# A change to a kernel

A Trainium2 kernel in raw Bass. Each change is traced through the code before it is run; then its result is given, and at the end why.

## The inputs

From the reference program:

~~~python
kernel_name = 'mk_macaron_d1_jaxref_r8_61f9f3'
~~~

The reference program's inputs, by name, type and shape:

~~~text
L0_attn_hidden_states: float32 [16, 256, 256]
L0_attn_W_in: float32 [256, 1064]
L0_attn_conv_w: float32 [544, 4]
L0_attn_conv_b: float32 [544]
L0_attn_A_log: float32 [8]
L0_attn_D_skip: float32 [8]
L0_attn_dt_bias: float32 [8]
L0_attn_norm_w: float32 [512]
L0_attn_W_out: float32 [512, 256]
L0_ffn_Wg: float32 [2, 256]
L0_ffn_W0a: float32 [512, 256]
L0_ffn_b0a: float32 [512]
L0_ffn_W0b: float32 [256, 512]
L0_ffn_b0b: float32 [256]
L0_ffn_W1a: float32 [512, 256]
L0_ffn_b1a: float32 [512]
L0_ffn_W1b: float32 [256, 512]
L0_ffn_b1b: float32 [256]
~~~

## The kernel

This version passes the check below. Parts that the changes do not touch are left out, as marked.

~~~python
from contextlib import ExitStack
import concourse.bass as bass
from concourse import mybir
F32 = mybir.dt.float32
F32R = mybir.dt.float32r
ALU = mybir.AluOpType
ACT = mybir.ActivationFunctionType
P = 128
BATCH, SEQ, D = 16, 256, 256
TOKENS = BATCH * SEQ
BLOCK = 512
NBLK = TOKENS // BLOCK
TPB = BLOCK // P
SPB = BLOCK // SEQ
NTILE = TOKENS // P
KD = D // P
FF = 512
NEXP = 2
HT = NEXP * FF // P
DI = 512
NQ = DI // P
NH, HD = 8, 64
NS = 16
TAPS = 4
EPS = 1e-5
W_X, W_G, W_BC, W_DT, W_COLS = 0, DI, 2 * DI, 2 * DI + P, 2 * DI + P + NH
C_ROW = 32
(Q_WG, Q_B0, Q_CW, Q_CB, Q_DS, Q_NW, Q_DTB, Q_AL, Q_END) = (
    0, KD * 2, KD * 2 + HT, KD * 2 + HT + 5 * TAPS, KD * 2 + HT + 5 * TAPS + 5,
    KD * 2 + HT + 5 * TAPS + 5 + NQ, KD * 2 + HT + 5 * TAPS + 5 + 2 * NQ,
    KD * 2 + HT + 5 * TAPS + 5 + 2 * NQ + NH, KD * 2 + HT + 5 * TAPS + 5 + 2 * NQ + 2 * NH)
K_ID, K_TRI, K_SUF, K_MASK, K_NF, K_END = 0, 4 * P, 5 * P, 6 * P, 10 * P, 10 * P + 1
A_LOW, A_HIGH = 60.0, 28.7
FAST = 200.0
def macaron(nc, x, wa, wb, win, wout, params, consts, bout, out):
    ctx = ExitStack()
    with ctx:
        def sb(name, cols, dt=F32):
            return ctx.enter_context(nc.sbuf_tensor(name, [P, cols], dt))
        def sem(name):
            return ctx.enter_context(nc.semaphore(name))
        X = sb("X", NTILE * D)[:, :].rearrange("p (n d) -> p n d", d=D)
        wa_hi = sb("wa_hi", KD * HT * P, F32R)[:, :].rearrange("p (k n) -> p k n", k=KD)
        wa_lo = sb("wa_lo", KD * HT * P, F32R)[:, :].rearrange("p (k n) -> p k n", k=KD)
        wb_hi = sb("wb_hi", HT * D, F32R)[:, :].rearrange("p (k n) -> p k n", k=HT)
        wb_lo = sb("wb_lo", HT * D, F32R)[:, :].rearrange("p (k n) -> p k n", k=HT)
        wi_hi = sb("wi_hi", KD * W_COLS, F32R)[:, :].rearrange("p (k n) -> p k n", k=KD)
        wi_lo = sb("wi_lo", KD * W_COLS, F32R)[:, :].rearrange("p (k n) -> p k n", k=KD)
        wo_hi = sb("wo_hi", NQ * D, F32R)[:, :].rearrange("p (k n) -> p k n", k=NQ)
        wo_lo = sb("wo_lo", NQ * D, F32R)[:, :].rearrange("p (k n) -> p k n", k=NQ)
        wg_hi = sb("wg_hi", KD * 2, F32R)[:, :].rearrange("p (k n) -> p k n", k=KD)
        wg_lo = sb("wg_lo", KD * 2, F32R)[:, :].rearrange("p (k n) -> p k n", k=KD)
        prm = sb("prm", Q_END)
        cst = sb("cst", K_END)
        ident4 = cst[:, K_ID:K_ID + 4 * P]
        ident = cst[:, K_ID:K_ID + P]
        bo = sb("bo", 2 * D)
        xn = sb("xn", TPB * D)[:, :].rearrange("p (n d) -> p n d", d=D)
        xt_hi = sb("xt_hi", KD * BLOCK, F32R)[:, :].rearrange("p (k n) -> p k n", k=KD)
        xt_lo = sb("xt_lo", KD * BLOCK, F32R)[:, :].rearrange("p (k n) -> p k n", k=KD)
        n_wa, n_wb, n_wi, n_wo = KD * HT * P, HT * D, KD * W_COLS, NQ * D
        stage = sb("stage", n_wa + n_wb + n_wi + n_wo)
        st_wa = stage[:, 0:n_wa]
        st_wb = stage[:, n_wa:n_wa + n_wb]
        st_wi = stage[:, n_wa + n_wb:n_wa + n_wb + n_wi]
        st_wo = stage[:, n_wa + n_wb + n_wi:n_wa + n_wb + n_wi + n_wo]
# ... lines 67 to 79 left out
        rstd = sb("rstd", TPB)
# ... lines 81 to 88 left out
        DEC = sb("DEC", 4 * NTILE * NH)
# ... lines 90 to 109 left out
        with nc.sbuf_tensor("hid_hi", [P, HT * BLOCK], F32R) as hh, nc.sbuf_tensor("hid_lo", [P, HT * BLOCK], F32R) as hl:
            hid_hi = hh[:, :].rearrange("p (k n) -> p k n", k=HT)
            hid_lo = hl[:, :].rearrange("p (k n) -> p k n", k=HT)
        y_hi = [sb(f"y_hi{n}", BLOCK, F32R)[:, :] for n in range(2)]
        y_lo = [sb(f"y_lo{n}", BLOCK, F32R)[:, :] for n in range(2)]
        M = [M0, sb("M1", NH * P)]
        yg = [yg0, sb("yg1", BLOCK)]
        sq = [sq0, sb("sq1", BLOCK)]
# ... lines 118 to 122 left out
        bank = [ctx.enter_context(nc.psum_tensor(f"bank{n}", [P, 512], F32)) for n in range(8)]
        ring, l2p, l1p = bank[0:2], bank[2:4], bank[4:6]
        gatep, dtp = bank[6], bank[7]
        decp, pxp, hp, yp, op = bank[2:4], bank[4], bank[5], bank[6], bank[7]
        s_prm, s_cst, s_bo, s_wa, s_wb, s_wi, s_wo, s_out = (
            sem(n) for n in ("params_in", "consts_in", "biases_in", "wa_in", "wb_in", "wi_in", "wo_in", "stored"))
        s_x = [sem(f"x_in{n}") for n in range(NBLK)]
        w_scaled, w_hi, w_lo = sem("w_scaled"), sem("w_hi"), sem("w_lo")
        s_const, bias_half = sem("const_set"), sem("bias_half")
        def Phase(name, events):
            return {e: sem(f"{name}_{e}") for e in events}
# ... lines 134 to 137 left out
        fa = Phase("ffn1", ffn_events)
        fb = Phase("ffn2", ffn_events)
        def dve_stats(v, f, s, blk, mvs, wait):
            wait()
            for t in range(TPB):
                ins = v.bn_stats(st6[:, t, :], X[:, blk * TPB + t, :])
            ins.then_inc(f["bn"], 1)
            v.wait_ge(f["bn"], s + 1)
            v.memset(veps[:, :], EPS)
            for t in range(TPB):
                ins = v.bn_aggr(mvs[:, t, :], st6[:, t, :])
            ins.then_inc(f["mv"], 1)
            v.wait_ge(f["mv"], s + 1)
            v.tensor_tensor(veps[:, :], veps[:, :], mvs[:, :, 1], ALU.add).then_inc(f["stats"], 1)
        def pool_rstd(g, f, s, dst):
            g.wait_ge(f["stats"], s + 1)
            g.tensor_tensor(dst, veps[:, :], mhalf[:, :], ALU.pow).then_inc(f["rstd"], 1)
        def dve_apply(v, f, s, blk, mean, rs, first):
            v.wait_ge(f["rstd"], s + 1)
            if not first:
                v.wait_ge(f["xt"], 2 * s)
            for t in range(TPB):
                ins = v.tensor_scalar(xn[:, t, :], X[:, blk * TPB + t, :], mean(t), rs(t),
                                      ALU.subtract, ALU.mult)
            ins.then_inc(f["xn"], 1)
        def pe_turn(pe, f, s, first):
            pe.wait_ge(f["xn"], s + 1)
            for k in range(KD):
                if not first:
                    pe.wait_ge(f["xlo"], 2 * s - 1 + k)
                for t in range(TPB):
                    ins = pe.transpose(ring[k][:, t * P:(t + 1) * P], xn[:, t, k * P:(k + 1) * P], ident)
                ins.then_inc(f["xt"], 1)
        def act_hi(a, f, s):
            for k in range(KD):
                a.wait_ge(f["xt"], 2 * s + k + 1)
                a.activation(xt_hi[:, k, :], ring[k][:, :], ACT.Copy).then_inc(f["xhi"], 1)
        def dve_lo(v, f, s):
            for k in range(KD):
                v.wait_ge(f["xhi"], 2 * s + k + 1)
                v.tensor_tensor(xt_lo[:, k, :], ring[k][:, :], xt_hi[:, k, :].bitcast(F32),
                                ALU.subtract).then_inc(f["xlo"], 1)
        def product(pe, dst, lhs, rhs, ks):
            ks = list(ks)
            for n, k in enumerate(ks):
                pe.matmul(dst, lhs(0, k), rhs(0, k), start=(n == 0), stop=False)
                pe.matmul(dst, lhs(0, k), rhs(1, k), start=False, stop=False)
                ins = pe.matmul(dst, lhs(1, k), rhs(0, k), start=False, stop=(n == len(ks) - 1))
            return ins
        xt = (xt_hi, xt_lo)
        wa2, wb2, wi2, wo2, wg2 = (wa_hi, wa_lo), (wb_hi, wb_lo), (wi_hi, wi_lo), (wo_hi, wo_lo), (wg_hi, wg_lo)
        hid2, y2 = (hid_hi, hid_lo), (y_hi, y_lo)
        def own(dt, i):
            return 2 * i - 1 if dt else i
        def pe_ffn(pe, f, i, dt, first, last):
            s = 0 if first else own(dt, i)
            pe.wait_ge(f["xlo"], 2 * s + 2)
            if not first:
                pe.wait_ge(f["gate_read"], i)
            for t in range(TPB):
                ins = product(pe, gatep[:, 2 * t:2 * t + 2], lambda a, k: xt[a][:, k, t * P:(t + 1) * P],
                              lambda a, k: wg2[a][:, k, :], range(KD))
            ins.then_inc(f["gate"], 1)
            for m in range(HT):
                if not (first and m < 2):
                    pe.wait_ge(f["act"], i * HT + m - 1)
                ins = product(pe, l1p[m % 2][:, :], lambda a, k: wa2[a][:, k, m * P:(m + 1) * P],
                              lambda a, k: xt[a][:, k, :], range(KD))
                ins.then_inc(f["l1"], 1)
            if dt and not first:
                pe_turn(pe, f, 2 * i, False)
            for t in range(TPB):
                if not (first and t < 2):
                    pe.wait_ge(f["comb"], i * TPB + t - 1)
                for e in range(NEXP):
                    if t == 0:
                        pe.wait_ge(f["hlo"], i * HT + 4 * e + 4)
                    ins = product(pe, l2p[t % 2][:, e * D:(e + 1) * D],
                                  lambda a, k: hid2[a][:, k, t * P:(t + 1) * P],
                                  lambda a, k: wb2[a][:, k, :], range(4 * e, 4 * e + 4))
                ins.then_inc(f["l2"], 1)
                if t == 0:
                    if dt and not first:
                        pe_dt(pe, f, 2 * i, i - 1)
                    if not last:
                        pe_turn(pe, f, own(dt, i + 1), False)
        def pe_dt(pe, f, s, b, first=False):
            pe.wait_ge(f["xlo"], 2 * s + 2)
            if not first:
                pe.wait_ge(f["dt_read"], b)
            for t in range(TPB):
                ins = product(pe, dtp[:, NH * t:NH * (t + 1)], lambda a, k: xt[a][:, k, t * P:(t + 1) * P],
                              lambda a, k: wi2[a][:, k, W_DT:W_DT + NH], range(KD))
            ins.then_inc(f["dt"], 1)
        def act_ffn(a, f, i, dt, first, last):
            for m in range(HT):
                n = i * HT + m
                a.wait_ge(f["l1"], n + 1)
                if not (first and m < 2):
                    a.wait_ge(f["hlo"], n - 1)
                func = ACT.Gelu if m < HT // NEXP else ACT.Relu
                a.activation(hid[m % 2], l1p[m % 2][:, :], func, bias=prm[:, Q_B0 + m:Q_B0 + m + 1]).then_inc(f["act"], 1)
                a.wait_ge(f["act"], n + 1)
                a.activation(hid_hi[:, m, :], hid[m % 2], ACT.Copy).then_inc(f["hhi"], 1)
            if dt and not first:
                act_hi(a, f, 2 * i)
                a.wait_ge(f["dt"], i)
            if not last:
                act_hi(a, f, own(dt, i + 1))
        def dve_ffn(v, f, i, dt, first, last):
            v.wait_ge(f["gate"], i + 1)
            v.tensor_copy(logit, gatep[:, 0:2 * TPB].rearrange("p (n d) -> p n d", d=2)).then_inc(f["gate_read"], 1)
            v.wait_ge(f["gate_read"], i + 1)
            v.tensor_tensor(sel[:, :], logit[:, :, 0], logit[:, :, 1], ALU.is_ge).then_inc(f["picked"], 1)
            v.wait_ge(f["picked"], i + 1)
            if not first:
                v.wait_ge(f["xb"], i * TPB)
            v.tensor_scalar(m0h[:, :], sel[:, :], 0.5, None, ALU.mult)
            v.tensor_scalar(m1h[:, :], sel[:, :], -0.5, 0.5, ALU.mult, ALU.add).then_inc(f["masks"], 1)
            def lo(m):
                v.wait_ge(f["hhi"], i * HT + m + 1)
                v.tensor_tensor(hid_lo[:, m, :], hid[m % 2], hid_hi[:, m, :].bitcast(F32),
                                ALU.subtract).then_inc(f["hlo"], 1)
            def combine(t):
                n = i * TPB + t
                v.wait_ge(f["l2"], n + 1)
                v.wait_ge(f["xb"], n + 1)
                v.scalar_tensor_tensor(out=part[:, t % 2, :], in0=l2p[t % 2][:, 0:D], scalar=m0h[:, t:t + 1],
                                       in1=xb[:, t, :], op0=ALU.mult, op1=ALU.add).then_inc(f["half"], 1)
                v.wait_ge(f["half"], n + 1)
                v.scalar_tensor_tensor(out=X[:, i * TPB + t, :], in0=l2p[t % 2][:, D:2 * D], scalar=m1h[:, t:t + 1],
                                       in1=part[:, t % 2, :], op0=ALU.mult, op1=ALU.add).then_inc(f["comb"], 1)
            for m in range(0, 2):
                lo(m)
            if dt and not first:
                dve_stats_mixer(v, f, i)
            for m in range(2, 4):
                lo(m)
            if dt and not first:
                dve_apply_mixer(v, f, 2 * i, i - 1)
            if not last:
                dve_stats_own(v, f, own(dt, i + 1), i + 1)
            for m in range(4, 8):
                lo(m)
            if dt and not first:
                dve_lo(v, f, 2 * i)
            if not last:
                dve_apply_own(v, f, own(dt, i + 1), i + 1)
            combine(0)
            if dt and not first:
                dve_dt_read(v, f, i - 1)
            if not last:
                dve_lo(v, f, own(dt, i + 1))
            for t in range(1, TPB):
                combine(t)
        def dve_stats_own(v, f, s, blk, first=False):
            def there():
                if f is fa:
                    if isinstance(blk, int):
                        v.wait_ge(s_x[blk], 16)
                    else:
                        for n in range(NBLK):
                            v.wait_ge(s_x[n], 16)
                else:
                    v.wait_ge(mx["fin"], NTILE)
            dve_stats(v, f, s, blk, mv, there)
        def dve_apply_own(v, f, s, blk, first=False):
            dve_apply(v, f, s, blk, lambda t: mv[:, t, 0:1], lambda t: rstd[:, t:t + 1], first)
        def dve_stats_mixer(v, f, i, s=None):
            b = i - 1
            dve_stats(v, f, 2 * i if s is None else s, b, mvm,
                      lambda: v.wait_ge(f["comb"], i * TPB))
            v.tensor_copy(mv2[:, bass.ds(b * TPB, TPB), :], mvm[:, :, :]).then_inc(f["mvkept"], 1)
        def dve_apply_mixer(v, f, s, b, first=False):
            v.wait_ge(f["mvkept"], b + 1)
            dve_apply(v, f, s, b, lambda t: mv2[:, b * TPB + t, 0:1],
                      lambda t: rstd2[:, bass.ds(b * TPB + t, 1)], first)
        def dve_dt_read(v, f, b):
            v.wait_ge(f["dt"], b + 1)
            v.tensor_copy(dt_raw[:, bass.ds(b * TPB * NH, TPB * NH)], dtp[:, 0:TPB * NH]).then_inc(f["dt_read"], 1)
        def pool_ffn(g, f, i, dt, first, last):
            if dt and not first:
                pool_rstd(g, f, 2 * i, rstd2[:, bass.ds((i - 1) * TPB, TPB)])
            if not last:
                pool_rstd(g, f, own(dt, i + 1), rstd[:, :])
            g.wait_ge(f["masks"], i + 1)
            for t in range(TPB):
                n = i * TPB + t
                if not first:
                    g.wait_ge(f["comb"], n - TPB + 1)
                if not (first and t == 0):
                    g.wait_ge(f["xb"], n)
                g.tensor_tensor(xb[:, t, :], X[:, i * TPB + t, :], bo[:, D:2 * D], ALU.add)
                g.tensor_scalar(bsel, bo[:, 0:D], m0h[:, t:t + 1], None, ALU.mult).then_inc(f["xb0"], 1)
                g.wait_ge(f["xb0"], n + 1)
                g.tensor_tensor(xb[:, t, :], xb[:, t, :], bsel, ALU.add).then_inc(f["xb"], 1)
        def blocks(eng, step):
            step(0, True, False)
            with eng.Fori(1, NBLK - 1) as i:
                step(i, False, False)
            step(NBLK - 1, False, True)
        mx = Phase("mix", ("xn", "xhi",
            "full0", "full1", "free0", "free1", "dec", "tap", "silu", "bcsilu", "xd", "bwcp", "px", "xdt", "decp",
            "scan", "mm0", "mm1", "hp", "hst", "yp", "ysum", "yg", "sq", "ssq0", "ssq", "yhi", "ylo", "op", "yv", "yr",
            "fin"))
        full, free, mm = (mx["full0"], mx["full1"]), (mx["free0"], mx["free1"]), (mx["mm0"], mx["mm1"])
        SLOTS = ["T0", "T1", "BC", "x0", "x1", "x2", "x3", "S", "BCT", "g0", "g1", "CPT", "g2", "g3"]
        CONVS = ["BC", "x0", "x1", "x2", "x3"]
        PER = len(SLOTS) // 2
        def slot(i, what):
            j = SLOTS.index(what)
            return j % 2, i * PER + j // 2
        def fill(pe, sl, first=False):
# ... lines 351 to 354 left out
        def filled(eng, sl):
            b, n = sl
            eng.wait_ge(full[b], n + 1)
            return ring[b], free[b]
        def emptied(eng, sl):
            b, n = sl
            eng.wait_ge(free[b], n + 1)
        def pe_inproj(pe, sl, col, first=False):
# ... lines 363 to 365 left out
        def pe_turn_mix(pe, i, first):
            pe.wait_ge(mx["xn"], i + 1)
            for k in range(KD):
                dst, done = fill(pe, slot(i, f"T{k}"), first)
                for t in range(TPB):
                    ins = pe.transpose(dst[:, t * P:(t + 1) * P], xn[:, t, k * P:(k + 1) * P], ident)
                ins.then_inc(done, 1)
        def pe_conv_in(pe, i, n):
            if n == 0:
                for k in range(KD):
                    emptied(pe, slot(i, f"T{k}"))
            pe_inproj(pe, slot(i, CONVS[n]), W_X + (n - 1) * P if n else W_BC)
# ... lines 378 to 423 left out
        def pe_out(pe, n, b, first=False):
            if not first:
                pe.wait_ge(mx["fin"], n)
            pe.wait_ge(mx["ssq"], n + 1)
            pe.matmul(op[:, D:D + 1], ssq[b][:, :], ones[:, :], start=True, stop=True)
            pe.wait_ge(mx["ylo"], n + 1)
            product(pe, op[:, 0:D], lambda a, k: y2[a][b][:, k * P:(k + 1) * P],
                    lambda a, k: wo2[a][:, k, :], range(NQ)).then_inc(mx["op"], 1)
        def pe_mix(pe, i, first, last):
# ... lines 433 to 470 left out
                    pe_out(pe, n0 + c - 1, (c - 1) % 2, first and c == 1)
                if c == 0 and not last:
                    pe_conv_in(pe, i + 1, 0)
            if last:
                pe_out(pe, n0 + TPB - 1, 1)
        def conv_rows(n):
            return slice(0, C_ROW + NS) if n == 0 else slice(0, P)
        def tap_count(i, n, back):
            return i * 5 * 3 + (n // 2 * 6 + (back - 1) * 2 + n % 2 + 1 if n < 4 else 12 + back)
        def act_raw(a, i, n, first):
            src, done = filled(a, slot(i, CONVS[n]))
            r = conv_rows(n)
            if not first:
                if n == 0:
                    a.wait_ge(mx["bcsilu"], i)
                else:
                    a.wait_ge(mx["silu"], (i - 1) * NQ + n)
            cw = Q_CW + n * TAPS
            a.activation(raw[n][r, :], src[r, :], ACT.Copy)
            a.activation(acc[n][r, :], src[r, :], ACT.Identity, bias=prm[r, Q_CB + n:Q_CB + n + 1],
                         scale=prm[r, cw + 3:cw + 4]).then_inc(done, 1)
        def dve_tap(v, i, n, back):
            if back == 1:
                emptied(v, slot(i, CONVS[n]))
            else:
                v.wait_ge(mx["tap"], tap_count(i, n, back - 1))
            r = conv_rows(n)
            rows = raw[n][r, :].rearrange("p (s t) -> p s t", s=SPB)
            accs = acc[n][r, :].rearrange("p (s t) -> p s t", s=SPB)
            w = Q_CW + n * TAPS + 3 - back
            v.scalar_tensor_tensor(out=accs[:, :, back:], in0=rows[:, :, 0:SEQ - back], scalar=prm[r, w:w + 1],
                                   in1=accs[:, :, back:], op0=ALU.mult, op1=ALU.add).then_inc(mx["tap"], 1)
        def act_silu_bc(a, i, first):
            a.wait_ge(mx["tap"], tap_count(i, 0, 3))
            if not first:
                b, n = slot(i - 1, "BCT")
                a.wait_ge(full[b], n + 1)
            a.activation(bt[0:NS, :], acc[0][0:NS, :], ACT.Silu)
            a.activation(ct[0:NS, :], acc[0][C_ROW:C_ROW + NS, :], ACT.Silu).then_inc(mx["bcsilu"], 1)
        def act_silu_x(a, i, q, first):
            a.wait_ge(mx["tap"], tap_count(i, 1 + q, 3))
            if not first:
                if q == 0:
                    a.wait_ge(mx["px"], i * TPB)
                a.wait_ge(mx["xd"], (i - 1) * NQ + q + 1)
            a.activation(xs[:, q, :], acc[1 + q], ACT.Silu).then_inc(mx["silu"], 1)
# ... lines 517 to 530 left out
        def act_out(a, i, c, first):
            n = i * TPB + c
            if not (first and c < 2):
                a.wait_ge(mx["ssq"], n - 1)
            a.wait_ge(mx["yg"], n + 1)
            a.activation(sq[c % 2][:, :], yg[c % 2][:, :], ACT.Square).then_inc(mx["sq"], 1)
            if not (first and c < 2):
                a.wait_ge(mx["op"], n - 1)
            a.activation(y_hi[c % 2], yg[c % 2][:, :], ACT.Copy).then_inc(mx["yhi"], 1)
        def act_xt_hi(a, i, first):
            for k in range(KD):
                src, _ = filled(a, slot(i, f"T{k}"))
                if k == 0 and not first:
                    b, n = slot(i - 1, "g3")
                    a.wait_ge(full[b], n + 1)
                a.activation(xt_hi[:, k, :], src[:, :], ACT.Copy).then_inc(mx["xhi"], 1)
        def dve_xt_lo(v, i):
            for k in range(KD):
                v.wait_ge(mx["xhi"], 2 * i + k + 1)
                b, _ = slot(i, f"T{k}")
                v.tensor_tensor(xt_lo[:, k, :], ring[b][:, :], xt_hi[:, k, :].bitcast(F32),
                                ALU.subtract).then_inc(free[b], 1)
        def act_ahead(a, i, c, first):
            if c == 0:
                act_xt_hi(a, i, first)
                act_raw(a, i, 0, first)
            elif c == 1:
                act_raw(a, i, 1, first)
                act_raw(a, i, 2, first)
            elif c == 2:
                act_silu_bc(a, i, first)
                act_raw(a, i, 3, first)
                act_raw(a, i, 4, first)
            else:
                for q in range(NQ):
                    act_silu_x(a, i, q, first)
        def dve_ahead(v, i, c, first):
            if c == 0:
                dve_xt_lo(v, i)
            for back in range(1, TAPS):
                if c == 3:
                    dve_tap(v, i, 4, back)
                elif c:
                    dve_tap(v, i, 2 * c - 2, back)
                    dve_tap(v, i, 2 * c - 1, back)
# ... lines 576 to 598 left out
                act_out(a, i, c, first)
                if c % 2 and not last:
                    act_ahead(a, i + 1, c, False)
        def dve_scan_half(v, i, c, half, first):
            n = (i * TPB + c) * 2 + half
            v.wait_ge(mx["decp"], n + 1)
            if not (first and c == 0):
                v.wait_ge(mm[half], i * TPB + c)
            v.tensor_tensor_scan(decay[half][:, :], decp[half][:, :], ident4, 0.0,
                                 ALU.mult, ALU.add).then_inc(mx["scan"], 1)
        def matrix(eng, i, c, half, first):
            n = i * TPB + c
            if c == 0:
                emptied(eng, slot(i, "S"))
            if not (first and c < 2):
                eng.wait_ge(mx["yp"], n - 1)
            eng.wait_ge(mx["scan"], 2 * n + half + 1)
            eng.tensor_tensor(M[c % 2][:, half * 4 * P:(half + 1) * 4 * P].rearrange("p (h t) -> p h t", h=4),
                              decay[half][:, :].rearrange("p (h t) -> p h t", h=4),
                              scores[:, c * P:(c + 1) * P].unsqueeze(1).broadcast_to([P, 4, P]),
                              ALU.mult).then_inc(mm[half], 1)
# ... lines 620 to 659 left out
        def dve_mean_square(v, n, first=False):
            if not first:
                v.wait_ge(mx["yr"], n)
            v.wait_ge(mx["op"], n + 1)
            v.tensor_scalar(yv[:, :], op[:, D:D + 1], 1.0 / DI, EPS, ALU.mult, ALU.add).then_inc(mx["yv"], 1)
# ... lines 665 to 668 left out
        def pool_rms(g, n, first=False):
            if not first:
                g.wait_ge(mx["fin"], n)
            g.wait_ge(mx["yv"], n + 1)
            g.tensor_tensor(yr[:, :], yv[:, :], mhalf[:, 0:1], ALU.pow).then_inc(mx["yr"], 1)
        def pool_out(g, i, c, first):
# ... lines 675 to 679 left out
            g.wait_ge(mx["yhi"], n + 1)
            g.tensor_tensor(y_lo[b], yg[b][:, :], y_hi[b].bitcast(F32), ALU.subtract).then_inc(mx["ylo"], 1)
            g.wait_ge(mx["ssq0"], n + 1)
            g.tensor_tensor(ssq[b][:, :], sq[b][:, 0:P], sq[b][:, P:2 * P], ALU.add).then_inc(mx["ssq"], 1)
        def pool_mix(g, i, first, last):
            n0 = i * TPB
            if not first:
                pool_rms(g, n0 - 2)
            matrix(g, i, 0, 1, first)
            for c in range(TPB):
                if c >= 2:
                    pool_rms(g, n0 + c - 2, first and c == 2)
                if c + 1 < TPB:
# ... lines 693 to 706 left out
        def dve_mix_xn(v, i, first):
            if not first:
                filled(v, slot(i - 1, "T1"))
            for t in range(TPB):
                ins = v.tensor_scalar(xn[:, t, :], X[:, i * TPB + t, :], mv2[:, i * TPB + t, 0:1],
                                      rstd2[:, bass.ds(i * TPB + t, 1)], ALU.subtract, ALU.mult)
            ins.then_inc(mx["xn"], 1)
        def dve_mix(v, i, first, last):
            n0 = i * TPB
# ... lines 716 to 724 left out
            matrix(v, i, 0, 0, first)
            if not last:
                dve_mix_xn(v, i + 1, False)
            for c in range(TPB):
                if c >= 2:
                    dve_mean_square(v, n0 + c - 2, first and c == 2)
                if c + 1 < TPB:
# ... lines 732 to 746 left out
                    dve_mean_square(v, n0 - 1)
                if c and not last:
                    dve_ahead(v, i + 1, c, False)
            if last:
                for n in (n0 + 2, n0 + 3):
                    dve_mean_square(v, n)
                    dve_final(v, n)
        tail = Phase("dt", ("v", "av", "e", "u", "ln", "um1", "z", "den", "rec", "q", "q2", "ez", "dt0", "dt",
                            "clip", "eA", "a1", "a2", "a3", "a", "dA", "cum", "P", "done"))
        NA = NTILE * NH
        tmp = [stage[:, n * NA:(n + 1) * NA] for n in range(8)]
        t_v, t_a, t_e, t_u, t_l, t_z, t_r, t_q = tmp
        dt_all, dA_all = dec4[:, 1, :], dec4[:, 0, :]
        def per_head(col):
            return eA[:, col * NH:(col + 1) * NH].unsqueeze(1).broadcast_to([P, NTILE, NH])
        def by_head(ap):
            return ap.rearrange("p (n h) -> p n h", h=NH)
        def dve_tail(v):
            def step(ins, s):
                ins.then_inc(s, 1)
                v.wait_ge(s, 1)
            v.wait_ge(fa["dt_read"], NBLK)
            step(v.tensor_tensor(by_head(t_v), by_head(dt_raw[:, :]),
                                 prm[:, Q_DTB:Q_DTB + NH].unsqueeze(1).broadcast_to([P, NTILE, NH]), ALU.add), tail["v"])
# ... lines 771 to 795 left out
        def act_tail(a):
            a.wait_ge(tail["av"], 1)
            a.activation(t_e, t_a, ACT.Exp, scale=-1.0).then_inc(tail["e"], 1)
            a.wait_ge(tail["clip"], 2)
            a.activation(eA[:, 2 * NH:4 * NH], eA[:, 0:2 * NH], ACT.Exp).then_inc(tail["eA"], 1)
            a.wait_ge(tail["u"], 1)
            a.activation(t_l, t_u, ACT.Ln).then_inc(tail["ln"], 1)
            a.wait_ge(tail["a"], 1)
            a.wait_ge(tail["um1"], 1)
            a.activation(t_u, t_a, ACT.Exp, scale=-1.0).then_inc(tail["dA"], 1)
            a.wait_ge(tail["cum"], 1)
            a.activation(dec4[:, 2, :], yp[:, 0:NA], ACT.Exp, scale=-1.0).then_inc(tail["P"], 1)
            a.activation(dec4[:, 3, :], yp[:, NA:2 * NA], ACT.Exp, scale=-1.0).then_inc(tail["P"], 1)
        def pe_tail(pe):
            pe.wait_ge(tail["a"], 1)
            pe.matmul(yp[:, 0:NA], cst[:, K_TRI:K_TRI + P], t_a, start=True, stop=True)
            pe.matmul(yp[:, NA:2 * NA], cst[:, K_SUF:K_SUF + P], t_a, start=True, stop=True).then_inc(tail["cum"], 1)
        block = ctx.enter_context(nc.Block())
        @block.sync
        def _(sp):
            xv = x.rearrange("(i t p) d -> i p t d", t=TPB, p=P)
            ov = out.rearrange("(i t p) d -> i p t d", t=TPB, p=P)
            sp.dma_start(X[:, 0:TPB, :], xv[0]).then_inc(s_x[0], 16)
            sp.dma_start(prm[:, :], params).then_inc(s_prm, 16)
            sp.dma_start(cst[:, :], consts).then_inc(s_cst, 16)
            sp.dma_start(st_wa, wa).then_inc(s_wa, 16)
            sp.dma_start(X[:, TPB:2 * TPB, :], xv[1]).then_inc(s_x[1], 16)
            sp.dma_start(st_wb, wb).then_inc(s_wb, 16)
            sp.dma_start(bo[:, :], bout).then_inc(s_bo, 16)
            sp.dma_start(st_wi, win).then_inc(s_wi, 16)
            sp.dma_start(st_wo, wout).then_inc(s_wo, 16)
            for n in range(2, NBLK):
                sp.dma_start(X[:, n * TPB:(n + 1) * TPB, :], xv[n]).then_inc(s_x[n], 16)
            with sp.Fori(0, NBLK) as i:
                sp.wait_ge(fb["comb"], i * TPB + TPB)
                sp.dma_start(ov[i], X[:, bass.ds(i * TPB, TPB), :]).then_inc(s_out, 16)
            sp.wait_ge(s_out, 16 * NBLK)
        @block.gpsimd
        def _(g):
            g.memset(mhalf[:, :], -0.5).then_inc(s_const, 1)
            g.memset(ones[:, :], 1.0).then_inc(s_const, 1)
            g.wait_ge(s_const, 2)
            pool_rstd(g, fa, 0, rstd[:, :])
            g.wait_ge(bias_half, 2)
            blocks(g, lambda i, first, last: pool_ffn(g, fa, i, True, first, last))
            pool_rstd(g, fa, 2 * NBLK - 1, rstd2[:, (NBLK - 1) * TPB:NTILE])
            blocks(g, lambda i, first, last: pool_mix(g, i, first, last))
            pool_rstd(g, fb, 0, rstd[:, :])
            blocks(g, lambda i, first, last: pool_ffn(g, fb, i, False, first, last))
        @block.scalar
        def _(a):
            def hi(dst, src, wait):
                wait()
                a.activation(dst.rearrange("p k n -> p (k n)"), src, ACT.Copy).then_inc(w_hi, 1)
            hi(wg_hi, prm[:, Q_WG:Q_WG + KD * 2], lambda: a.wait_ge(s_prm, 16))
            hi(wa_hi, st_wa, lambda: a.wait_ge(s_wa, 16))
            act_hi(a, fa, 0)
            hi(wb_hi, st_wb, lambda: a.wait_ge(s_wb, 16))
            hi(wi_hi, st_wi, lambda: a.wait_ge(s_wi, 16))
            hi(wo_hi, st_wo, lambda: a.wait_ge(w_scaled, 1))
            blocks(a, lambda i, first, last: act_ffn(a, fa, i, True, first, last))
            act_hi(a, fa, 2 * NBLK - 1)
            act_tail(a)
            for c in range(TPB):
                act_ahead(a, 0, c, True)
            blocks(a, lambda i, first, last: act_mix(a, i, first, last))
            act_hi(a, fb, 0)
            blocks(a, lambda i, first, last: act_ffn(a, fb, i, False, first, last))
        @block.vector
        def _(v):
            def lo(dst, hi, src, n):
                v.wait_ge(w_hi, n + 1)
                v.tensor_tensor(dst.rearrange("p k n -> p (k n)"), src,
                                hi.rearrange("p k n -> p (k n)").bitcast(F32), ALU.subtract).then_inc(w_lo, 1)
            dve_stats_own(v, fa, 0, 0)
            v.wait_ge(s_prm, 16)
            lo(wg_lo, wg_hi, prm[:, Q_WG:Q_WG + KD * 2], 0)
            dve_apply_own(v, fa, 0, 0, True)
            lo(wa_lo, wa_hi, st_wa, 1)
            dve_lo(v, fa, 0)
            v.wait_ge(s_wo, 16)
            for q in range(NQ):
                ins = v.tensor_scalar(st_wo[:, q * D:(q + 1) * D], st_wo[:, q * D:(q + 1) * D],
                                      prm[:, Q_NW + q:Q_NW + q + 1], None, ALU.mult)
            ins.then_inc(w_scaled, 1)
            v.wait_ge(s_bo, 16)
            v.tensor_tensor(bo[:, 0:D], bo[:, 0:D], bo[:, D:2 * D], ALU.subtract).then_inc(bias_half, 1)
            v.wait_ge(bias_half, 1)
            v.tensor_scalar(bo[:, D:2 * D], bo[:, D:2 * D], 0.5, None, ALU.mult).then_inc(bias_half, 1)
            lo(wb_lo, wb_hi, st_wb, 2)
            lo(wi_lo, wi_hi, st_wi, 3)
            v.wait_ge(w_scaled, 1)
            lo(wo_lo, wo_hi, st_wo, 4)
            blocks(v, lambda i, first, last: dve_ffn(v, fa, i, True, first, last))
            dve_stats_mixer(v, fa, NBLK, 2 * NBLK - 1)
            dve_apply_mixer(v, fa, 2 * NBLK - 1, NBLK - 1)
            dve_lo(v, fa, 2 * NBLK - 1)
            dve_dt_read(v, fa, NBLK - 1)
            dve_mix_xn(v, 0, True)
            dve_tail(v)
            for c in range(TPB):
                dve_ahead(v, 0, c, True)
            blocks(v, lambda i, first, last: dve_mix(v, i, first, last))
            dve_stats_own(v, fb, 0, 0)
            dve_apply_own(v, fb, 0, 0, True)
            dve_lo(v, fb, 0)
            blocks(v, lambda i, first, last: dve_ffn(v, fb, i, False, first, last))
        @block.tensor
        def _(pe):
            pe.wait_ge(s_cst, 16)
            pe_turn(pe, fa, 0, True)
            pe.wait_ge(w_lo, 5)
            pe.wait_ge(s_const, 2)
            blocks(pe, lambda i, first, last: pe_ffn(pe, fa, i, True, first, last))
            pe_turn(pe, fa, 2 * NBLK - 1, False)
            pe_dt(pe, fa, 2 * NBLK - 1, NBLK - 1)
            pe.wait_ge(fa["dt_read"], NBLK)
            pe_tail(pe)
            pe_turn_mix(pe, 0, True)
            for n in range(5):
                pe_conv_in(pe, 0, n)
            pe.wait_ge(tail["P"], 2)
            blocks(pe, lambda i, first, last: pe_mix(pe, i, first, last))
            pe.wait_ge(mx["fin"], NTILE)
            pe_turn(pe, fb, 0, True)
            blocks(pe, lambda i, first, last: pe_ffn(pe, fb, i, False, first, last))
def kernel(**inputs):
    import numpy as np
# ... lines 924 to 927 left out
    def tiles(w, k):
        return np.ascontiguousarray(w.reshape(k, P, -1).transpose(1, 0, 2).reshape(P, -1))
    def rows(v):
        return np.broadcast_to(v.reshape(1, -1), (P, v.size))
    wa = tiles(np.concatenate([a["ffn_W0a"], a["ffn_W1a"]]).T, KD)
# ... lines 933 to 942 left out
    prm = np.zeros((P, Q_END), f)
# ... lines 944 to 947 left out
        for at, lo, hi in ([(0, DI, DI + NS), (C_ROW, DI + NS, DI + 2 * NS)] if n == 0 else
                           [(0, (n - 1) * P, n * P)]):
# ... lines 950 to 956 left out
    cst = np.zeros((P, K_END), f)
    cst[:, K_ID:K_ID + 4 * P] = np.tile(np.eye(P, dtype=f), (1, 4))
# ... lines 959 to 965 left out
    args = [nc.dram_tensor(f"in_{n}", v.shape, F32, kind="ExternalInput").ap() for n, v in arrays.items()]
    out = nc.dram_tensor("out_0", (TOKENS, D), F32, kind="ExternalOutput").ap()
# ... lines 968 to 971 left out
~~~

## The check

Each version is built for the chip and then run in the instruction-level simulator with its race detector on. The run must end, and the outputs must be finite and agree with the reference within bounds. A version can fail by a data race, a semaphore race, a deadlock, NaN or inf, wrong values, a read of memory that it has not written, or a refusal by the build. The simulator fills memory that was never written with NaN and refuses most reads of bytes that still belong to an earlier tile.

## Change 1, to the kernel above

~~~diff
--- before.py
+++ after.py
@@ -110,8 +110,9 @@
         with nc.sbuf_tensor("hid_hi", [P, HT * BLOCK], F32R) as hh, nc.sbuf_tensor("hid_lo", [P, HT * BLOCK], F32R) as hl:
             hid_hi = hh[:, :].rearrange("p (k n) -> p k n", k=HT)
             hid_lo = hl[:, :].rearrange("p (k n) -> p k n", k=HT)
-        y_hi = [sb(f"y_hi{n}", BLOCK, F32R)[:, :] for n in range(2)]
-        y_lo = [sb(f"y_lo{n}", BLOCK, F32R)[:, :] for n in range(2)]
+        gated_hi, gated_lo = sb("gated_hi", 2 * BLOCK, F32R), sb("gated_lo", 2 * BLOCK, F32R)
+        y_hi, y_lo = ([g[:, n * BLOCK:(n + 1) * BLOCK] for n in range(2)] for g in (gated_hi, gated_lo))
+        xt_last = tuple(g[:, :].rearrange("p (k n) -> p k n", k=KD) for g in (gated_hi, gated_lo))
         M = [M0, sb("M1", NH * P)]
         yg = [yg0, sb("yg1", BLOCK)]
         sq = [sq0, sb("sq1", BLOCK)]
@@ -127,7 +128,8 @@
         s_prm, s_cst, s_bo, s_wa, s_wb, s_wi, s_wo, s_out = (
             sem(n) for n in ("params_in", "consts_in", "biases_in", "wa_in", "wb_in", "wi_in", "wo_in", "stored"))
         s_x = [sem(f"x_in{n}") for n in range(NBLK)]
-        w_scaled, w_hi, w_lo = sem("w_scaled"), sem("w_hi"), sem("w_lo")
+        s_id = sem("identity_in")
+        w_scaled, w_hi, w_lo, w_hi2, w_lo2 = (sem(n) for n in ("w_scaled", "w_hi", "w_lo", "w_hi_late", "w_lo_late"))
         s_const, bias_half = sem("const_set"), sem("bias_half")
         def Phase(name, events):
             return {e: sem(f"{name}_{e}") for e in events}
@@ -160,22 +162,22 @@
                 ins = v.tensor_scalar(xn[:, t, :], X[:, blk * TPB + t, :], mean(t), rs(t),
                                       ALU.subtract, ALU.mult)
             ins.then_inc(f["xn"], 1)
-        def pe_turn(pe, f, s, first):
+        def pe_turn(pe, f, s, first, banks=ring):
             pe.wait_ge(f["xn"], s + 1)
             for k in range(KD):
                 if not first:
                     pe.wait_ge(f["xlo"], 2 * s - 1 + k)
                 for t in range(TPB):
-                    ins = pe.transpose(ring[k][:, t * P:(t + 1) * P], xn[:, t, k * P:(k + 1) * P], ident)
+                    ins = pe.transpose(banks[k][:, t * P:(t + 1) * P], xn[:, t, k * P:(k + 1) * P], ident)
                 ins.then_inc(f["xt"], 1)
-        def act_hi(a, f, s):
+        def act_hi(a, f, s, banks=ring, dst=xt_hi):
             for k in range(KD):
                 a.wait_ge(f["xt"], 2 * s + k + 1)
-                a.activation(xt_hi[:, k, :], ring[k][:, :], ACT.Copy).then_inc(f["xhi"], 1)
-        def dve_lo(v, f, s):
+                a.activation(dst[:, k, :], banks[k][:, :], ACT.Copy).then_inc(f["xhi"], 1)
+        def dve_lo(v, f, s, banks=ring, hi=xt_hi, dst=xt_lo):
             for k in range(KD):
                 v.wait_ge(f["xhi"], 2 * s + k + 1)
-                v.tensor_tensor(xt_lo[:, k, :], ring[k][:, :], xt_hi[:, k, :].bitcast(F32),
+                v.tensor_tensor(dst[:, k, :], banks[k][:, :], hi[:, k, :].bitcast(F32),
                                 ALU.subtract).then_inc(f["xlo"], 1)
         def product(pe, dst, lhs, rhs, ks):
             ks = list(ks)
@@ -189,7 +191,7 @@
         hid2, y2 = (hid_hi, hid_lo), (y_hi, y_lo)
         def own(dt, i):
             return 2 * i - 1 if dt else i
-        def pe_ffn(pe, f, i, dt, first, last):
+        def pe_gate(pe, f, i, dt, first):
             s = 0 if first else own(dt, i)
             pe.wait_ge(f["xlo"], 2 * s + 2)
             if not first:
@@ -198,6 +200,9 @@
                 ins = product(pe, gatep[:, 2 * t:2 * t + 2], lambda a, k: xt[a][:, k, t * P:(t + 1) * P],
                               lambda a, k: wg2[a][:, k, :], range(KD))
             ins.then_inc(f["gate"], 1)
+        def pe_ffn(pe, f, i, dt, first, last):
+            if dt or not first:
+                pe_gate(pe, f, i, dt, first)
             for m in range(HT):
                 if not (first and m < 2):
                     pe.wait_ge(f["act"], i * HT + m - 1)
@@ -206,6 +211,8 @@
                 ins.then_inc(f["l1"], 1)
             if dt and not first:
                 pe_turn(pe, f, 2 * i, False)
+            if dt and first:
+                pe.wait_ge(w_lo2, 1)
             for t in range(TPB):
                 if not (first and t < 2):
                     pe.wait_ge(f["comb"], i * TPB + t - 1)
@@ -221,10 +228,13 @@
                         pe_dt(pe, f, 2 * i, i - 1)
                     if not last:
                         pe_turn(pe, f, own(dt, i + 1), False)
-        def pe_dt(pe, f, s, b, first=False):
+                    elif dt:
+                        pe_turn_mix(pe, 0, True)
+                if dt and last and t:
+                    pe_conv_in(pe, 0, t - 1)
+        def pe_dt(pe, f, s, b, xt=xt):
             pe.wait_ge(f["xlo"], 2 * s + 2)
-            if not first:
-                pe.wait_ge(f["dt_read"], b)
+            pe.wait_ge(f["dt_read"], b)
             for t in range(TPB):
                 ins = product(pe, dtp[:, NH * t:NH * (t + 1)], lambda a, k: xt[a][:, k, t * P:(t + 1) * P],
                               lambda a, k: wi2[a][:, k, W_DT:W_DT + NH], range(KD))
@@ -283,11 +293,16 @@
                 dve_lo(v, f, 2 * i)
             if not last:
                 dve_apply_own(v, f, own(dt, i + 1), i + 1)
+            elif dt:
+                v.wait_ge(f["xt"], 4 * i + 2)
+                dve_mix_xn(v, 0, True)
             combine(0)
             if dt and not first:
                 dve_dt_read(v, f, i - 1)
             if not last:
                 dve_lo(v, f, own(dt, i + 1))
+            elif dt:
+                dve_xt_lo(v, 0)
             for t in range(1, TPB):
                 combine(t)
         def dve_stats_own(v, f, s, blk, first=False):
@@ -299,7 +314,7 @@
                         for n in range(NBLK):
                             v.wait_ge(s_x[n], 16)
                 else:
-                    v.wait_ge(mx["fin"], NTILE)
+                    v.wait_ge(mx["fin"], (blk + 1) * TPB if isinstance(blk, int) else NTILE)
             dve_stats(v, f, s, blk, mv, there)
         def dve_apply_own(v, f, s, blk, first=False):
             dve_apply(v, f, s, blk, lambda t: mv[:, t, 0:1], lambda t: rstd[:, t:t + 1], first)
@@ -471,7 +486,12 @@
                     pe_out(pe, n0 + c - 1, (c - 1) % 2, first and c == 1)
                 if c == 0 and not last:
                     pe_conv_in(pe, i + 1, 0)
+                if c == 1 and last:
+                    emptied(pe, slot(i, "g2"))
+                    emptied(pe, slot(i, "g3"))
+                    pe_turn(pe, fb, 0, True)
             if last:
+                pe_gate(pe, fb, 0, False, True)
                 pe_out(pe, n0 + TPB - 1, 1)
         def conv_rows(n):
             return slice(0, C_ROW + NS) if n == 0 else slice(0, P)
@@ -599,6 +619,8 @@
                 act_out(a, i, c, first)
                 if c % 2 and not last:
                     act_ahead(a, i + 1, c, False)
+                if c == 1 and last:
+                    act_hi(a, fb, 0)
         def dve_scan_half(v, i, c, half, first):
             n = (i * TPB + c) * 2 + half
             v.wait_ge(mx["decp"], n + 1)
@@ -686,6 +708,8 @@
             if not first:
                 pool_rms(g, n0 - 2)
             matrix(g, i, 0, 1, first)
+            if last:
+                pool_rstd(g, fb, 0, rstd[:, :])
             for c in range(TPB):
                 if c >= 2:
                     pool_rms(g, n0 + c - 2, first and c == 2)
@@ -725,6 +749,8 @@
             matrix(v, i, 0, 0, first)
             if not last:
                 dve_mix_xn(v, i + 1, False)
+            else:
+                dve_stats_own(v, fb, 0, 0)
             for c in range(TPB):
                 if c >= 2:
                     dve_mean_square(v, n0 + c - 2, first and c == 2)
@@ -747,6 +773,11 @@
                     dve_mean_square(v, n0 - 1)
                 if c and not last:
                     dve_ahead(v, i + 1, c, False)
+                if c == 0 and last:
+                    filled(v, slot(i, "T1"))
+                    dve_apply_own(v, fb, 0, 0, True)
+                if c == 2 and last:
+                    dve_lo(v, fb, 0)
             if last:
                 for n in (n0 + 2, n0 + 3):
                     dve_mean_square(v, n)
@@ -754,7 +785,7 @@
         tail = Phase("dt", ("v", "av", "e", "u", "ln", "um1", "z", "den", "rec", "q", "q2", "ez", "dt0", "dt",
                             "clip", "eA", "a1", "a2", "a3", "a", "dA", "cum", "P", "done"))
         NA = NTILE * NH
-        tmp = [stage[:, n * NA:(n + 1) * NA] for n in range(8)]
+        tmp = [stage[:, NQ * BLOCK + n * NA:NQ * BLOCK + (n + 1) * NA] for n in range(8)]
         t_v, t_a, t_e, t_u, t_l, t_z, t_r, t_q = tmp
         dt_all, dA_all = dec4[:, 1, :], dec4[:, 0, :]
         def per_head(col):
@@ -817,12 +848,15 @@
             ov = out.rearrange("(i t p) d -> i p t d", t=TPB, p=P)
             sp.dma_start(X[:, 0:TPB, :], xv[0]).then_inc(s_x[0], 16)
             sp.dma_start(prm[:, :], params).then_inc(s_prm, 16)
-            sp.dma_start(cst[:, :], consts).then_inc(s_cst, 16)
-            sp.dma_start(st_wa, wa).then_inc(s_wa, 16)
+            sp.dma_start(cst[:, 0:P], consts[:, 0:P]).then_inc(s_id, 16)
+            for k in range(KD):
+                half = slice(k * HT * P, (k + 1) * HT * P)
+                sp.dma_start(st_wa[:, half], wa[:, half]).then_inc(s_wa, 16)
             sp.dma_start(X[:, TPB:2 * TPB, :], xv[1]).then_inc(s_x[1], 16)
             sp.dma_start(st_wb, wb).then_inc(s_wb, 16)
             sp.dma_start(bo[:, :], bout).then_inc(s_bo, 16)
             sp.dma_start(st_wi, win).then_inc(s_wi, 16)
+            sp.dma_start(cst[:, P:K_END], consts[:, P:K_END]).then_inc(s_cst, 16)
             sp.dma_start(st_wo, wout).then_inc(s_wo, 16)
             for n in range(2, NBLK):
                 sp.dma_start(X[:, n * TPB:(n + 1) * TPB, :], xv[n]).then_inc(s_x[n], 16)
@@ -836,88 +870,114 @@
             g.memset(ones[:, :], 1.0).then_inc(s_const, 1)
             g.wait_ge(s_const, 2)
             pool_rstd(g, fa, 0, rstd[:, :])
+            def split(dst_hi, dst_lo, src, n):
+                flat_hi, flat_lo = (d.rearrange("p k n -> p (k n)") for d in (dst_hi, dst_lo))
+                g.tensor_copy(flat_hi, src).then_inc(w_hi2, 1)
+                g.wait_ge(w_hi2, n)
+                g.tensor_tensor(flat_lo, src, flat_hi.bitcast(F32), ALU.subtract).then_inc(w_lo2, 1)
+            g.wait_ge(s_wb, 16)
+            split(wb_hi, wb_lo, st_wb, 1)
+            g.wait_ge(s_bo, 16)
+            g.tensor_tensor(bo[:, 0:D], bo[:, 0:D], bo[:, D:2 * D], ALU.subtract).then_inc(bias_half, 1)
+            g.wait_ge(bias_half, 1)
+            g.tensor_scalar(bo[:, D:2 * D], bo[:, D:2 * D], 0.5, None, ALU.mult).then_inc(bias_half, 1)
             g.wait_ge(bias_half, 2)
-            blocks(g, lambda i, first, last: pool_ffn(g, fa, i, True, first, last))
+            pool_ffn(g, fa, 0, True, True, False)
+            g.wait_ge(s_wi, 16)
+            split(wi_hi, wi_lo, st_wi, 2)
+            g.wait_ge(s_wo, 16)
+            g.wait_ge(s_prm, 16)
+            for q in range(NQ):
+                ins = g.tensor_scalar(st_wo[:, q * D:(q + 1) * D], st_wo[:, q * D:(q + 1) * D],
+                                      prm[:, Q_NW + q:Q_NW + q + 1], None, ALU.mult)
+            ins.then_inc(w_scaled, 1)
+            g.wait_ge(w_scaled, 1)
+            split(wo_hi, wo_lo, st_wo, 3)
+            with g.Fori(1, NBLK - 1) as i:
+                pool_ffn(g, fa, i, True, False, False)
+            pool_ffn(g, fa, NBLK - 1, True, False, True)
             pool_rstd(g, fa, 2 * NBLK - 1, rstd2[:, (NBLK - 1) * TPB:NTILE])
             blocks(g, lambda i, first, last: pool_mix(g, i, first, last))
-            pool_rstd(g, fb, 0, rstd[:, :])
             blocks(g, lambda i, first, last: pool_ffn(g, fb, i, False, first, last))
         @block.scalar
         def _(a):
-            def hi(dst, src, wait):
-                wait()
-                a.activation(dst.rearrange("p k n -> p (k n)"), src, ACT.Copy).then_inc(w_hi, 1)
-            hi(wg_hi, prm[:, Q_WG:Q_WG + KD * 2], lambda: a.wait_ge(s_prm, 16))
-            hi(wa_hi, st_wa, lambda: a.wait_ge(s_wa, 16))
-            act_hi(a, fa, 0)
-            hi(wb_hi, st_wb, lambda: a.wait_ge(s_wb, 16))
-            hi(wi_hi, st_wi, lambda: a.wait_ge(s_wi, 16))
-            hi(wo_hi, st_wo, lambda: a.wait_ge(w_scaled, 1))
+            a.wait_ge(s_prm, 16)
+            a.activation(wg_hi.rearrange("p k n -> p (k n)"), prm[:, Q_WG:Q_WG + KD * 2], ACT.Copy).then_inc(w_hi, 1)
+            for k in range(KD):
+                a.wait_ge(s_wa, 32)
+                a.activation(wa_hi[:, k, :], st_wa[:, k * HT * P:(k + 1) * HT * P], ACT.Copy).then_inc(w_hi, 1)
+                a.wait_ge(fa["xt"], k + 1)
+                a.activation(xt_hi[:, k, :], ring[k][:, :], ACT.Copy).then_inc(fa["xhi"], 1)
             blocks(a, lambda i, first, last: act_ffn(a, fa, i, True, first, last))
-            act_hi(a, fa, 2 * NBLK - 1)
+            act_xt_hi(a, 0, True)
+            act_raw(a, 0, 0, True)
+            act_raw(a, 0, 1, True)
+            act_raw(a, 0, 2, True)
+            act_raw(a, 0, 3, True)
+            act_hi(a, fa, 2 * NBLK - 1, l1p, xt_last[0])
+            act_raw(a, 0, 4, True)
+            act_silu_bc(a, 0, True)
+            for q in range(NQ):
+                act_silu_x(a, 0, q, True)
             act_tail(a)
-            for c in range(TPB):
-                act_ahead(a, 0, c, True)
             blocks(a, lambda i, first, last: act_mix(a, i, first, last))
-            act_hi(a, fb, 0)
             blocks(a, lambda i, first, last: act_ffn(a, fb, i, False, first, last))
         @block.vector
         def _(v):
-            def lo(dst, hi, src, n):
-                v.wait_ge(w_hi, n + 1)
-                v.tensor_tensor(dst.rearrange("p k n -> p (k n)"), src,
-                                hi.rearrange("p k n -> p (k n)").bitcast(F32), ALU.subtract).then_inc(w_lo, 1)
             dve_stats_own(v, fa, 0, 0)
             v.wait_ge(s_prm, 16)
-            lo(wg_lo, wg_hi, prm[:, Q_WG:Q_WG + KD * 2], 0)
+            v.wait_ge(w_hi, 1)
+            v.tensor_tensor(wg_lo.rearrange("p k n -> p (k n)"), prm[:, Q_WG:Q_WG + KD * 2],
+                            wg_hi.rearrange("p k n -> p (k n)").bitcast(F32), ALU.subtract).then_inc(w_lo, 1)
             dve_apply_own(v, fa, 0, 0, True)
-            lo(wa_lo, wa_hi, st_wa, 1)
-            dve_lo(v, fa, 0)
-            v.wait_ge(s_wo, 16)
-            for q in range(NQ):
-                ins = v.tensor_scalar(st_wo[:, q * D:(q + 1) * D], st_wo[:, q * D:(q + 1) * D],
-                                      prm[:, Q_NW + q:Q_NW + q + 1], None, ALU.mult)
-            ins.then_inc(w_scaled, 1)
-            v.wait_ge(s_bo, 16)
-            v.tensor_tensor(bo[:, 0:D], bo[:, 0:D], bo[:, D:2 * D], ALU.subtract).then_inc(bias_half, 1)
-            v.wait_ge(bias_half, 1)
-            v.tensor_scalar(bo[:, D:2 * D], bo[:, D:2 * D], 0.5, None, ALU.mult).then_inc(bias_half, 1)
-            lo(wb_lo, wb_hi, st_wb, 2)
-            lo(wi_lo, wi_hi, st_wi, 3)
-            v.wait_ge(w_scaled, 1)
-            lo(wo_lo, wo_hi, st_wo, 4)
+            for k in range(KD):
+                v.wait_ge(w_hi, k + 2)
+                v.tensor_tensor(wa_lo[:, k, :], st_wa[:, k * HT * P:(k + 1) * HT * P], wa_hi[:, k, :].bitcast(F32),
+                                ALU.subtract).then_inc(w_lo, 1)
+                v.wait_ge(fa["xhi"], k + 1)
+                v.tensor_tensor(xt_lo[:, k, :], ring[k][:, :], xt_hi[:, k, :].bitcast(F32),
+                                ALU.subtract).then_inc(fa["xlo"], 1)
             blocks(v, lambda i, first, last: dve_ffn(v, fa, i, True, first, last))
             dve_stats_mixer(v, fa, NBLK, 2 * NBLK - 1)
+            for back in range(1, TAPS):
+                dve_tap(v, 0, 0, back)
+                dve_tap(v, 0, 1, back)
+            filled(v, slot(0, "T1"))
             dve_apply_mixer(v, fa, 2 * NBLK - 1, NBLK - 1)
-            dve_lo(v, fa, 2 * NBLK - 1)
+            dve_tap(v, 0, 2, 1)
+            dve_tap(v, 0, 3, 1)
+            dve_tap(v, 0, 2, 2)
+            dve_lo(v, fa, 2 * NBLK - 1, l1p, *xt_last)
+            dve_tap(v, 0, 3, 2)
+            dve_tap(v, 0, 2, 3)
+            dve_tap(v, 0, 3, 3)
+            for back in range(1, TAPS):
+                dve_tap(v, 0, 4, back)
             dve_dt_read(v, fa, NBLK - 1)
-            dve_mix_xn(v, 0, True)
             dve_tail(v)
-            for c in range(TPB):
-                dve_ahead(v, 0, c, True)
             blocks(v, lambda i, first, last: dve_mix(v, i, first, last))
-            dve_stats_own(v, fb, 0, 0)
-            dve_apply_own(v, fb, 0, 0, True)
-            dve_lo(v, fb, 0)
             blocks(v, lambda i, first, last: dve_ffn(v, fb, i, False, first, last))
         @block.tensor
         def _(pe):
+            pe.wait_ge(s_id, 16)
+            pe_turn(pe, fa, 0, True)
+            pe.wait_ge(w_lo, 3)
+            pe_ffn(pe, fa, 0, True, True, False)
+            pe.wait_ge(w_lo2, 3)
+            with pe.Fori(1, NBLK - 1) as i:
+                pe_ffn(pe, fa, i, True, False, False)
+            pe_ffn(pe, fa, NBLK - 1, True, False, True)
+            pe_conv_in(pe, 0, 3)
+            pe_turn(pe, fa, 2 * NBLK - 1, False, l1p)
+            pe_conv_in(pe, 0, 4)
+            pe_dt(pe, fa, 2 * NBLK - 1, NBLK - 1, xt_last)
             pe.wait_ge(s_cst, 16)
-            pe_turn(pe, fa, 0, True)
-            pe.wait_ge(w_lo, 5)
             pe.wait_ge(s_const, 2)
-            blocks(pe, lambda i, first, last: pe_ffn(pe, fa, i, True, first, last))
-            pe_turn(pe, fa, 2 * NBLK - 1, False)
-            pe_dt(pe, fa, 2 * NBLK - 1, NBLK - 1)
             pe.wait_ge(fa["dt_read"], NBLK)
             pe_tail(pe)
-            pe_turn_mix(pe, 0, True)
-            for n in range(5):
-                pe_conv_in(pe, 0, n)
             pe.wait_ge(tail["P"], 2)
             blocks(pe, lambda i, first, last: pe_mix(pe, i, first, last))
             pe.wait_ge(mx["fin"], NTILE)
-            pe_turn(pe, fb, 0, True)
             blocks(pe, lambda i, first, last: pe_ffn(pe, fb, i, False, first, last))
 def kernel(**inputs):
     import numpy as np
~~~

### Trace

1. The hunks in order.
- `gated_hi`/`gated_lo` replace four `y_hi`/`y_lo` buffers. `xt_last` views the same bytes.
- Semaphores `s_id`, `w_hi2` and `w_lo2` are new.
- `pe_turn`, `act_hi` and `dve_lo` take banks and destinations. `pe_gate` is split from `pe_ffn`.
- The first ffn waits `w_lo2 >= 1` before l2. The last fa block carries `pe_turn_mix(0)` and `pe_conv_in(0, 0..2)`.
- `dve_ffn` last adds `dve_mix_xn` and `dve_xt_lo`. The fb stats wait becomes `(blk + 1) * TPB`.
- The last mix block carries the fb turn, hi, rstd, stats, apply, lo and gate.
- `tmp` moves up by `NQ * BLOCK` = 2048 columns.
- The constant and `wa` loads are split. Pool takes over the wb/wi/wo splits and the bias work. ACT, DVE and PE heads and bridges are reordered.

2. Start-up. `s_wa` gets 16 from each of two loads. Could a partial count pass? ACT waits 32 in both trips, the full sum, so both halves have landed. `w_hi` goes 1 (wg), 2, 3 (wa), and DVE waits 1, 2, 3. `w_lo` reaches 3, which PE awaits. PE's transpose reads only `cst[:, 0:P]`, covered by `s_id`. ACT's k=0 needs `xt >= 1`, which needs `xn`, which needs Pool's rstd and DVE's apply. DVE's apply comes after `w_hi >= 1` only, so no cycle.

3. Pool splits. `w_hi2` and `w_lo2` count 1, 2, 3. Each subtract waits on its own copy, and the in-place scaling of `st_wo` waits `w_scaled`. The sources wait `s_wb`, `s_wi`, `s_wo` and `s_prm`. All operands are SBUF, which Pool may access. PE reads wb after `w_lo2 >= 1`, and wi/wo only after `w_lo2 >= 3`. Pool reaches split 2 after `pool_ffn(0)`, whose waits need only block 0's l2 and the own stats; no wait runs back from split 2. The bias chain has `bias_half` 1 then 2, on Pool itself.

4. Last fa block, i=7. Does `dve_mix_xn(0)` overwrite `xn` under PE? It waits `xt >= 30`. The turn s=14 ends at 2*14+2 = 30, so the transposes have completed. Does `pe_turn_mix(0, True)` overwrite unread ring banks? `pe_dt(s=14)`, just before it, waits `xlo >= 30`, so both banks are read. ACT's `xt_hi` write waits the new full counts. Those transposes follow `pe_dt`'s matmuls, and the Trainium skill's TensorE page has MATMULs complete in program order.

5. Slots in that block. At t=1 BC waits for T0/T1 emptied by `dve_xt_lo`, which DVE reaches after `combine(0)` and `dve_dt_read`; both are fed before PE's t=1. At t=2 x0 uses bank 1. At t=3 x1 uses bank 0 and needs ACT's raw 0, which ACT reaches after `act_ffn`. No cycle.

6. The bridge. PE order is conv 3, turn s=15 into `l1p`, conv 4, dt. DVE stats wait `comb >= 32`. Taps (0,b),(1,b) give counts 1..6. Then apply s=15, after `filled(T1)`, so `xn` is free. Tap (3,1) needs conv 3, before the turn, and ACT's raw 3, before `act_hi`. Taps (2,1),(3,1),(2,2),(3,2),(2,3),(3,3) give 7..12 as `tap_count` says, and n=4 gives 13..15. The turn waits `xlo >= 29` and 30, both present. `l1p` was last read by activations behind the `hlo >= 64` wait. PE's dt waits `xlo >= 32`.

7. `gated_*` reuses the bytes of `hid_*`, whose scope has ended. Could `xt_last` destroy operands of l2 at t=3? ACT writes only after the s=15 transposes, issued after all l2 matmuls, and DVE writes after ACT's `xhi`. The later `y_hi` writes are far behind `pe_dt`: they need `yg`, which depends on the tail and hence on `dt_read`. Closed.

8. `tmp` now covers stage columns 2048..4095 of 7440. `xs` and `acc` are written before the tail. If `acc` lay in those columns, `t_v` could overwrite it before ACT's silu. Their placement is left out. The shift is exactly the width of `xs`; the printed lines show no overlap and do not exclude one. Likewise a use of `cst` beyond P inside `dve_tail` before a PE-derived wait is left out; PE itself waits `s_cst` before the tail.

9. Last mix block, i=7. `dve_stats_own` waits `fin >= 4`, long met. Pool's rstd waits those stats, which DVE issues before its loop. Apply at c=0 waits `filled(T1)` and rstd. PE at c=1 waits g2 and g3 emptied (56 on each bank), then `xn`. ACT hi at c=1 and DVE lo at c=2 follow. No printed wait closes a cycle. `xt_hi` is rewritten only after transposes behind all in-projections.

10. `pe_gate(fb, 0)` writes `gatep` = bank 6, the same bank as `yp`. Can it overwrite y of chunk n0+3 = 31? Its wait `xlo >= 2` comes from DVE at c=2, before DVE's c=3 work, so this wait does not close it. The other PE wait is `pe_out(30)` at c=3: `fin >= 30`, the final of tile 29. The mean square of tile 29 stands at the top of DVE's c=3. Its final is in the left-out lines, as is the read of `yp`. If the final follows that read, and `pe_out` follows `pe_y(3)`, bank 6 is free. Pairing the early mean square with a late final fits the printed `dve_mean_square(v, n0 - 1)` at the end of an iteration, but the order is not printed.

11. Into fb. PE waits `fin >= 32` before l1, and `pe_ffn` skips the gate once, so gate counts stay i+1. Block 1's stats wait 8, later ones 32. Pool's and ACT's fb s=0 steps occur once each, their old copies being removed. The hid buffers are rewritten only after `fin >= 32`.

12. All printed counts and orders close. The riskiest new access is the gate product into bank 6; `pe_out`'s `pe.wait_ge(mx["fin"], n)` with n=30 probably closes it. If it does not, a race on bank 6 comes first. The shifted `tmp` is the second risk. The forecast is a pass with moderate confidence.

Verdict before the run: it passes the check (chance of passing: 64 in 100).

### Result

The version failed with a data race.

~~~text
PsumBankConflict: PSUM bank conflict (core 0): PE WRITE(bank6) and the earlier DVE READ(bank6) both use PSUM bank 6, partitions 0-31, and nothing orders them: the earlier instruction is DVE instruction #946 and engine PE is only synchronized with DVE instructions through #945.
Prior Instruction I-2461 : DVE TensorTensor wait:S[mix_yp]>=32 out=[dt.float32@yg1_set:[[512, 128], [1, 512]]] in=[dt.float32@bank6_set:[[512, 128], [1, 512]], dt.float32@stage_set+4480:[[7440, 128], [512, 4], [1, 128]]] op=AluOpType.add  update:S[mix_ysum]++1
Current Instruction I-4420 :  PE Matmult wait:S[ffn2_xlo]>=2 out=[dt.float32@bank6_set:[[512, 128], [1, 2]]] in=[dt.float32r@wg_hi_set:[[4, 128], [1, 2]], dt.float32r@xt_hi_set:[[1024, 128], [1, 128]]] start_tensor_calc=True stop_tensor_calc=False tile_size=(128, 128) tile_position=(0, 0) 
~~~

## Trying a fix

Steps 10 and 12 name this risk: I-4420 is `pe_gate`'s write, synchronized through DVE #945; #946, I-2461, reads bank 6 after `mix_yp>=32`. The gate needs an order after that read. `pe_out` of chunk 31 supplies it through `ylo`, `yhi` and `yg`, each at 32.

~~~diff
--- before.py
+++ after.py
@@ -492,6 +492,6 @@
                     pe_turn(pe, fb, 0, True)
             if last:
+                pe_out(pe, n0 + TPB - 1, 1)
                 pe_gate(pe, fb, 0, False, True)
-                pe_out(pe, n0 + TPB - 1, 1)
         def conv_rows(n):
             return slice(0, C_ROW + NS) if n == 0 else slice(0, P)
~~~

ACT reads `yg[1]` after `yg >= 32`, so the sum that wrote `yg1` from bank 6 must have finished. Pool's `ylo` follows `yhi`, and the gate now follows `pe_out`'s wait on it. No count changes, and nothing before `dve_ffn` awaits the gate, so no cycle arises. The left-out aliases of `stage`, including those that the shifted `tmp` might meet, could still hide a second fault; the check had already passed the tail when it stopped. Chance of passing: 87 in 100.

The patched version passed the check.

The run confirms that the gate after `pe_out` of chunk 31 is ordered behind DVE's read; the patched version was not run on a chip. The patch cures the fault. It gives up the gate's place ahead of that `pe_out`, though not ahead of `fin >= NTILE`. That `yg` follows the sum rests on left-out lines. A wait on the read's own event before `pe_gate` is another place to mend.

## Why change 1 failed

PE's write and DVE's read of one PSUM bank, in the same 32-partition quadrant, need an order, whichever columns they touch; the message applies that rule. Before the change `pe.wait_ge(mx["fin"], NTILE)` stood ahead of the ffn2 gate.

The fault could also show on a chip. The gate writes columns 0 to 7, within the 512 that DVE reads. The Trainium skill's PSUM page says that such overlapping accesses raise `PSUM_COLLISION`, with reads mostly wrong.

The trace in hindsight. Step 10 asked the right question about bank 6 and chunk 31, then leaned on `pe.wait_ge(mx["fin"], n)` with n=30, which step 12 says "probably closes it". It does not, and step 12's "All printed counts and orders close" is false for bank 6. That count names the final of tile 29. It would cover chunk 31's read only if that final were issued after the read, an order assumed rather than shown. The printed code leaves `fin >= NTILE` standing after the gate that it used to guard, and `pe_out`'s waits with n=31 come one call too late. Step 12 forecast a pass from that assumption.

Step 3 has a harmless slip: it says that the waits of `pool_ffn(0)` need block 0's l2. In that first call Pool waits for block 1's stats, for `masks` and for its own counts. These need block 0's gate and its first l1 tiles, but no l2 product.

The second risk, the shifted `tmp` of step 8, stands unchanged in the patched version, so the check found no fault there. Counts in the other steps recount correctly: 56 for g2 and g3, 30 and 32 for `xlo`, 7440 stage columns.

To carry over. When a matmul moves ahead of a phase-end wait and its output shares a PSUM bank with the old phase, find the wait that covers the last reader of that bank. A count for an earlier tile counts only if its increment is shown to follow that read.
